# A change to a kernel

A Trainium2 kernel in raw Bass. Each change is traced through the code before it is run; then its result is given, and at the end why.

## The inputs

From the reference program:

~~~python
kernel_name = 'mk_gnn_resnorm_d4_gnn_r16_9bc49c'
~~~

The reference program's inputs, by name, type and shape:

~~~text
x: float32 [3125, 128]
src: int32 [50000]
dst: int32 [50000]
edge_attr_128: float32 [50000, 128]
edge_weight: float32 [50000]
L0_gnn_W1: float32 [128, 128]
L0_gnn_b1: float32 [128]
L0_gnn_W2: float32 [128, 128]
L0_gnn_b2: float32 [128]
L0_gnn_W3: float32 [128, 128]
L0_gnn_b3: float32 [128]
L1_gnn_weight_l: float32 [128, 128]
L1_gnn_weight_r: float32 [128, 128]
L1_gnn_att: float32 [1, 4, 32]
L1_gnn_bias: float32 [128]
L2_gnn_W_f: float32 [384, 128]
L2_gnn_b_f: float32 [128]
L2_gnn_W_s: float32 [384, 128]
L2_gnn_b_s: float32 [128]
L3_gnn_conv_W: float32 [10, 128, 128]
L3_gnn_conv_b: float32 [10, 128]
L3_gnn_ln_g: float32 [10, 128]
L3_gnn_ln_b: float32 [10, 128]
L3_gnn_res_W: float32 [128, 128]
L3_gnn_res_b: float32 [128]
L3_gnn_res_g: float32 [128]
L3_gnn_res_beta: float32 [128]
~~~

## The kernel

This version passes the check below. Parts that the changes do not touch are left out, as marked.

~~~python
import numpy as np
import concourse.bass as bass
from concourse import mybir
F32 = mybir.dt.float32
I32 = mybir.dt.int32
BF16 = mybir.dt.bfloat16
F32R = mybir.dt.float32r
ALU = mybir.AluOpType
ACT = mybir.ActivationFunctionType
AX = mybir.AxisListType
N = 3125
E = 50000
D = 128
T = 125
NS = N // T
# ... lines 16 to 20 left out
ER = T
# ... lines 22 to 24 left out
def wait_alone(eng, c, sem, value):
    eng.wait_ge(sem, value)
    eng.sem_inc(c["ticks"], 1)
class Order:
    def __init__(self, eng, sem):
        self.eng, self.sem, self.n, self.base = eng, sem, 0, 0
    def link(self, ins):
        ins.then_inc(self.sem, 1)
        self.n += 1
        self.eng.wait_ge(self.sem, self.base + self.n)
class Semaphores:
    def __init__(self, nc):
        self.nc, self.taken, self.c, self.stages = nc, [], {}, 0
    def take(self, name):
        self.taken.append(self.nc.alloc_semaphore(name))
        return self.taken[-1]
# ... lines 41 to 49 left out
def dram_scratch(nc):
    return {
        "edges": nc.dram_tensor("edge_list", [E + 128, 4], F32).ap(),
# ... lines 53 to 58 stand in the diff
    }
def constants(g, o, c, ramp_i, ready):
    g.iota(ramp_i, [[1, 640]], base=0, channel_multiplier=0)
    g.iota(c["lane_i"][:, :], [[0, 1]], base=0, channel_multiplier=1)
    g.memset(c["ones"][:, :], 1.0)
    g.memset(c["ident"][:, :], 0.0)
# ... lines 65 to 81 left out
HELD = 2
# ... lines 83 to 88 left out
def edge_lanes(nc, c, d, x_src, x_dst, x_w, x, columns):
    from contextlib import ExitStack
    with ExitStack() as ctx:
        def sb(name, shape, dt=F32):
            return ctx.enter_context(nc.sbuf_tensor(name, shape, dt))
# ... lines 94 to 96 left out
        before = c["h_t"][0:ER, 2 * EC:3 * EC].bitcast(I32)
# ... lines 98 to 149 left out
        (s_ld, s_ls, s_lw, s_pad, s_el, s_st, s_lp, s_thr, s_self, s_mask, s_wp, s_v, s_bl, s_cn, s_sr, s_sz, s_ex, s_sm, s_of, s_sh, s_bg,
         s_lt, s_tab, s_p, s_lx, s_xt, s_xc, s_q, s_k) = (c["sems"].take("lanes_" + n) for n in names)
        s_gl = [c["sems"].take(f"lanes_gathered_{k}") for k in range(GC)]
        s_fix = c["sems"].take("lanes_made_local")
        block = ctx.enter_context(nc.Block(no_gpsimd_drain=True))
        @block.sync
        def _(sp):
# ... lines 157 to 161 left out
            sp.dma_start(d["edges"][E:E + 128, :], pad[:, :]).then_inc(s_st, 16)
            sp.wait_ge(s_el, 1)
            sp.wait_ge(s_wp, 2)
            for r in SPREAD:
                sp.dma_start(d["edges"][0:E, :].rearrange("(p c) w -> p (c w)", p=ER)[r, :], el[r, :, :].rearrange("p c w -> p (c w)")).then_inc(s_st, 16)
        @block.scalar
        def _(act):
            last = (slice(0, ER - 1 - (ER - 1) % 16), slice(ER - 1 - (ER - 1) % 16, ER - 1))
# ... lines 170 to 180 left out
            nc.scalar.activation(el[:, :, 3], qf[:, 0, :], ACT.Copy, scale=float(G)).then_inc(s_wp, 1)
# ... lines 182 to 246 left out
                t = nc.tensor.transpose(p_t[:, s // 4 % GC, s % 4, 0:T], xn[:, s, :], c["ident"][0:T, 0:T])
# ... lines 248 to 256 left out
                    m = nc.tensor.transpose(p_t[:, k, w, :], lanes[:, k, :, w], c["ident"][:, :])
# ... lines 258 to 323 left out
def build_adjacency(nc, c, d, stage, ly):
    from contextlib import ExitStack
    with ExitStack() as ctx:
        def sb(name, shape, dt=F32):
            return ctx.enter_context(nc.sbuf_tensor(name, shape, dt))
# ... lines 329 to 361 left out
         s_af, s_ao, s_t6, s_mb, s_mk, s_d, s_v, s_in, s_rt, s_n, s_t, s_c, s_po, s_of) = (c["sems"].take("build_" + n) for n in names)
        s_st = c["adj_stored"]
        units = [(b, j, u) for b in range(NSP) for j, u in enumerate(UNITS[b])]
        ends = [sum(len(UNITS[k]) for k in range(b + 1)) for b in range(NSP)]
        slot = [(b + NSP - HELD) % 2 for b in range(NSP)]
# ... lines 367 to 410 left out
        def _(dve):
# ... lines 412 to 448 left out
            for n, (b, j, u) in enumerate(units):
# ... lines 450 to 461 left out
                vec.tensor_tensor(cell[:, k, 0:m, :].rearrange("p q (s j) -> p q s j", j=G), marks[:, h % 2, at:at + m, :].unsqueeze(3).to_broadcast([128, m, NS, G]),
                                  members[:, h % 2, at:at + m, :].unsqueeze(2).to_broadcast([128, m, NS, G]), ALU.mult).then_inc(s_oh, 1)
                if n == PLACED_AT:
                    dve.wait_ge(s_xs, 1)
                    vec.tensor_scalar(c["extra_cells"][:, :], xps[:, 0:UO], float(NS * G), float(NS * G * (HELD * GB - 1)), ALU.mult, ALU.add)
                    vec.tensor_scalar(c["extra_column"][:, :], xps[0:1, 0:UO], float(G), float(G * (HELD * GB - 1)), ALU.mult, ALU.add).then_inc(s_xp, 1)
                    vec.tensor_scalar(steps[:, :], c["ramp"][0:1, 0:UO], float(EL), float(EL), ALU.mult, ALU.add).then_inc(s_xv, 1)
                if n == LISTED_AT:
# ... lines 470 to 473 left out
                    vec.tensor_scalar(c["extra_first"][:, :], steps[:, :], float(E), None, ALU.min).then_inc(s_xl, 1)
# ... lines 475 to 490 left out
        def _(pe):
            pe.wait_ge(s_p, 2)
            pe.sem_inc(s_omm, 1)
# ... lines 494 to 531 left out
            nc.tensor.transpose(p_r, c["dinv_n"][:, :], c["ident"][0:T, 0:T]).then_inc(s_t, 1)
        @block.scalar
        def _(act):
            act.sem_inc(s_oc, 1)
# ... lines 536 to 555 left out
            for n, (b, j, u) in enumerate(units):
                act.wait_ge(s_mm, n + 1)
                if b >= 2 and j == 0:
                    act.wait_ge(s_st[slot[b]], b // 2 * 16)
# ... lines 560 to 575 left out
        def _(sp):
# ... lines 577 to 580 left out
            sp.sem_inc(s_of, 16)
            with sp.Fori(lo, hi) as i:
                e0 = sp.value_load(c["extra_first"][0:1, bass.ds(i, 1)], min_val=0, max_val=E)
                sp.dma_start(more[0:EL, bass.ds(i, 1), :].rearrange("p o w -> p (o w)"), d["edges"][bass.ds(e0, EL), :]).then_inc(s_of, 16)
                sp.sem_inc(s_om, 16)
            sp.sem_inc(s_om, 16)
            with sp.Fori(hi, total) as i:
                e0 = sp.value_load(c["extra_first"][0:1, bass.ds(i, 1)], min_val=0, max_val=E)
                sp.dma_start(more[0:EL, bass.ds(i, 1), :].rearrange("p o w -> p (o w)"), d["edges"][bass.ds(e0, EL), :]).then_inc(s_om, 16)
            for b in range(NSP):
                sp.wait_ge(s_blk, b + 1)
                first = ORDER[b] * BW
                sp.dma_start(c["degree_parts"][0:NS, first:first + BW], stage[T:T + 1, slot[b], :, :]).then_inc(s_dg, 16)
                sp.dma_start(d["adj"][ORDER[b]], stage[:, slot[b], :, :]).then_inc(s_st[slot[b]], 16)
            sp.wait_ge(s_dg, NSP * 16)
def shared_tensors(nc):
    def sb(name, shape, dt=F32):
        return nc.alloc_sbuf_tensor(name, shape, dt)
    return {
        "sems": Semaphores(nc),
# ... lines 601 to 608 stand in the diff
    }
CW = 500
COLS = [(k, min(CW, N - k)) for k in range(0, N, CW)]
NB = len(COLS) - 1
EPS = 1e-5
NEG = -float(2 ** 100)
# ... lines 615 to 618 left out
    def sb(name, shape, dt=F32):
        return stack.enter_context(nc.sbuf_tensor(name, shape, dt))
# ... lines 621 to 623 left out
NU = -(-E // 128)
UTL = -(-NU // 128)
FULL = E // 128 - 128 * (UTL - 1)
LAST = E - 128 * (E // 128)
PQ = 4
FILLERS = 6
KP = NU + NS - 1
KP += -KP % 32
NPB = KP // PQ
# ... lines 633 to 638 stand in the diff
        self.nc, self.c, self.d, self.x_src, self.x_dst = nc, c, d, x_src, x_dst
        whole = sb("unit_nodes_i", [128, 2, UTL, 128], I32)
        self.floats = sb("unit_nodes", [128, 2, UTL, 128])
        self.src_i, self.dst_i, self.src_f, self.dst_f = whole[:, 0, :, :], whole[:, 1, :, :], self.floats[:, 0, :, :], self.floats[:, 1, :, :]
        self.lanes = sb("unit_of_lane", [128, UTL])
        self.ends_i = sb("tile_ends_i", [128, NS - 1], I32)
        self.ends = sb("tile_ends", [128, NS - 1])
        self.below = sb("units_below", [128, UTL, NS - 1])
# ... lines 647 to 652 stand in the diff
        self.step = sb("next_lane", [128, 2, 128])
        self.edge = sb("far_lane", [128, 2, 128])
        self.differs = whole.ap().rearrange("p k t e -> p (k t e)")[:, 0:2 * KP].bitcast(F32).rearrange("p (k e) -> p k e", k=2)
        self.breaks = self.work[0:KC, :].rearrange("p (w a e) -> p w a e", w=4, a=4)
        self.broken = self.floats.ap().rearrange("p k t e -> p (k t e)")[0:KC, :].bitcast(BF16).rearrange("k (w a e) -> k w a e", w=4, a=4)
        self.ps = pb("path_psum", [128, 3, 512])
# ... lines 659 to 661 left out
        (self.s_ls, self.s_ld, self.s_pad, self.s_rm, self.s_p, self.s_v, self.s_bl, self.s_cn, self.s_ps, self.s_gr, self.s_pk, self.s_sf, self.s_pr,
         self.s_pd, self.s_dl, self.s_tr, self.s_tc, self.s_st, self.s_sh, self.s_nb, self.s_bm, self.s_bt, self.s_bs, self.s_ba, self.s_bc, self.s_pt) = (
            c["sems"].take("path_" + n) for n in names)
        self.o = None
    def loads(self, act):
        cut, mid = 128 * 128 * (UTL - 1), 128 * (E // 128)
        act.wait_ge(self.s_pad, 1)
        for row, x, sem in ((self.dst_i, self.x_dst, self.s_ld), (self.src_i, self.x_src, self.s_ls)):
            act.dma_start(row[:, 0:UTL - 1, :], x[0:cut].rearrange("(t p e) -> p t e", p=128, e=128)).then_inc(sem, 16)
            act.dma_start(row[0:FULL, UTL - 1, :], x[cut:mid].rearrange("(p e) -> p e", e=128)).then_inc(sem, 16)
# ... lines 672 to 684 stand in the diff
        g.memset(self.dst_i[:, UTL - 1, :], OUTSIDE)
        o.link(g.memset(self.src_i[:, UTL - 1, :], 0))
        pool.sem_inc(self.s_pad, 1)
        o.link(g.iota(self.ends_i[:, :], [[T, NS - 1]], base=T, channel_multiplier=0))
        for t in range(UTL):
# ... lines 690 to 693 left out
        for w, by in enumerate((1, -1)):
# ... lines 695 to 699 left out
        o.link(g.affine_select(out=by_head[:, :], in_=by_head[:, :], compare_op=ALU.is_ge, fill=0.0, base=0,
                               pattern=[[-HF, HEADS]], channel_multiplier=1))
        o.link(g.affine_select(out=by_head[:, :], in_=by_head[:, :], compare_op=ALU.is_ge, fill=0.0, base=HF - 1,
                               pattern=[[HF, HEADS]], channel_multiplier=-1))
        pool.wait_ge(self.s_ls, 48)
        g.tensor_copy(self.src_f[:, :, :], self.src_i[:, :, :]).then_inc(self.s_sf, 1)
    def tensor(self, pe, n):
        nc, c, ps = self.nc, self.c, self.ps
# ... lines 708 to 713 left out
        if n == 3:
            pe.wait_ge(self.s_ps, 1)
            nc.tensor.matmul(ps[:, 1, 0:KP], c["ones"][0:NS - 1, :], self.passed[:, :], start=True, stop=True).then_inc(self.s_gr, 1)
# ... lines 717 to 725 left out
        if n == 7:
            pe.wait_ge(self.s_dl, 2)
            for a in range(4):
                m = nc.tensor.transpose(ps[0:KC, 1, a * 128:(a + 1) * 128], c["pair_dst"][:, a * KC:(a + 1) * KC], c["ident"][:, :])
            m.then_inc(self.s_tr, 1)
            pe.wait_ge(self.s_sh, 1)
            for w, k in enumerate((2, 0)):
                nc.tensor.matmul(ps[:, k, 0:KP], self.step[:, w, :], c["pair_dst"][:, :], start=True, stop=False)
                o, i = ((1, KP), (0, KP - 1)) if w == 0 else ((0, KP - 1), (1, KP))
                m = nc.tensor.matmul(ps[:, k, o[0]:o[1]], self.edge[:, w, :], c["pair_dst"][:, i[0]:i[1]], start=False, stop=True)
            m.then_inc(self.s_nb, 1)
# ... lines 737 to 742 stand in the diff
            m.then_inc(self.s_bt, 1)
        if n == 11:
            pe.wait_ge(self.s_bs, 1)
            pe.wait_ge(self.s_ba, 8)
            for w, e in ((0, 127), (1, 0)):
                for a in range(4):
                    m = nc.tensor.matmul(turned[0:1, w, a, 0:KC], self.breaks[:, 2 + w, a, e:e + 1], c["ident"][0:KC, 0:KC], start=True, stop=True)
            m.then_inc(self.s_pt, 1)
    def vector(self, dve, n):
        c, ps, vec, breaks = self.c, self.ps, self.nc.vector, self.breaks
# ... lines 753 to 761 left out
        if n == 2:
            dve.wait_ge(self.s_cn, 1)
            self.o.link(vec.scalar_tensor_tensor(self.after[:, :], c["lane"][0:NS - 1, 0:1], 1.0, ps[0:NS - 1, 0, 0:1], ALU.add, ALU.add))
            vec.tensor_scalar(self.passed[:, :], c["ramp"][0:NS - 1, 0:KP], self.after[:, 0:1], None, ALU.is_ge).then_inc(self.s_ps, 1)
        if n == 4:
            dve.wait_ge(self.s_gr, 1)
            self.o.link(vec.tensor_tensor(self.unit[:, :], c["ramp"][:, 0:KP], ps[:, 1, 0:KP], ALU.subtract))
            for t in range(UTL):
# ... lines 770 to 783 stand in the diff
            dve.wait_ge(self.s_nb, 1)
            for w, k in enumerate((2, 0)):
# ... lines 786 to 791 stand in the diff
                vec.tensor_tensor_scan(breaks[:, 2, a, :], breaks[:, 0, a, :], breaks[:, 0, a, :], 0.0, ALU.min, ALU.min).then_inc(self.s_ba, 1)
                vec.tensor_tensor_scan(breaks[:, 3, a, ::-1], breaks[:, 1, a, ::-1], breaks[:, 1, a, ::-1], 0.0, ALU.min, ALU.min).then_inc(self.s_ba, 1)
            dve.wait_ge(self.s_ba, 8)
            vec.tensor_copy(self.broken[:, :, :, :], breaks[:, :, :, :]).then_inc(self.s_bc, 1)
        if n == 12:
            dve.wait_ge(self.s_pt, 1)
            vec.tensor_copy(c["lane_passes"][0:1, :, :].rearrange("o w (a k) -> o w a k", a=4), turned[0:1, :, :, 0:KC])
# ... lines 799 to 806 left out
class Layers:
    def __init__(self, nc, c, ctx, tag, weights, vectors, norm, ring=None):
        sb, _ = scope(nc, ctx)
        self.c, self.tag, self.norm, self.weights, self.vectors = c, tag, norm, weights, vectors
        self.held = 0 if ring is None else HELD
        self.L = L = len(weights)
# ... lines 813 to 821 left out
    def take_weights(self):
        self.s_w = self.c["sems"].take(self.tag + "_weights_loaded")
    def take(self):
        self.s_a = [self.c["sems"].take(f"{self.tag}_adjacency_loaded_{k}") for k in range(2)]
    def make_ring(self, nc, ctx):
        sb, _ = scope(nc, ctx)
        self.ring = sb(self.tag + "_adjacency", [128, 2, NS, BW])
        self.take()
        self.s_first = [self.c["sems"].take(f"{self.tag}_first_adjacency_loaded_{k}") for k in range(FIRST_PARTS)]
        self.loads = 0
    def load(self, sp, d, n):
        sp.dma_start(self.ring[:, n % 2, :, :], d["adj"][n % NSP]).then_inc(self.s_a[n % 2], 16)
    def load_layer(self, eng, l):
        eng.dma_start(self.w[:, l, :], self.weights[l]).then_inc(self.s_w, 16)
        for r, v in enumerate(self.vectors):
            eng.dma_start(self.rows[r * self.L + l:r * self.L + l + 1, :], v[l].unsqueeze(0)).then_inc(self.s_w, 16)
# ... lines 838 to 840 left out
    def begin_ring(self, eng, d):
        for k, sem in enumerate(self.s_first):
            part = slice(k * NS // FIRST_PARTS, (k + 1) * NS // FIRST_PARTS)
            eng.dma_start(self.ring[:, 0, part, :], d["adj"][0][:, part, :]).then_inc(sem, 16)
# ... lines 845 to 851 left out
class NormTail:
    def __init__(self, nc, c, ctx, tag, other, work):
        sb, _ = scope(nc, ctx)
# ... lines 855 to 858 left out
        (self.s_t, self.s_c, self.s_sq, self.s_vr, self.s_ln, self.s_dv, self.s_o, self.s_e) = (c["sems"].take(f"{tag}_{n}") for n in (
# ... lines 860 to 892 left out
class NormHead:
    def __init__(self, nc, c, tag):
        self.nc, self.c = nc, c
        (self.s_t, self.s_c, self.s_sq, self.s_vr, self.s_ln, self.s_dv, self.s_o) = (c["sems"].take(f"{tag}_{n}") for n in (
# ... lines 897 to 934 left out
        sb, _ = scope(nc, ctx)
# ... lines 936 to 942 left out
        (self.s_t, self.s_tt, self.s_m, self.s_c, self.s_sq, self.s_v, self.s_ln, self.s_dv, self.s_o) = (c["sems"].take(f"out_{n}") for n in (
            "sum_ready", "tiles_turned", "features_summed", "tiles_centred", "squares_ready", "squares_summed", "log_ready", "deviation_ready", "tiles_scaled"))
        self.s_st = [c["sems"].take(f"out_stored_{k}") for k in range(2)]
# ... lines 946 to 976 left out
        vec = self.nc.vector
# ... lines 978 to 997 left out
class TablesTail:
    def __init__(self, nc, c, d, ctx, norm, weights, rows, room, path):
        sb, _ = scope(nc, ctx)
# ... lines 1001 to 1004 left out
        self.room = room[0:T, 0:NS * D].rearrange("r (s f) -> r s f", s=NS)
        self.s_w, self.s_m, self.s_p, self.s_r, self.s_c = (c["sems"].take("gat_" + n) for n in (
            "weights_loaded", "tiles_multiplied", "parts_ready", "rest_ready", "sources_copied"))
        self.s_st = [c["sems"].take(f"gat_sources_stored_{k}") for k in range(2)]
    def use(self, ps):
        self.target, self.source = ps[0:T, 0, :, :], ps[0:T, 1, :, :]
    def load(self, eng):
        for k, w in enumerate(self.weights):
            eng.dma_start(self.w[:, k * D:(k + 1) * D], w).then_inc(self.s_w, 16)
# ... lines 1014 to 1019 left out
        for t, ps in enumerate((self.target, self.source)):
# ... lines 1021 to 1051 left out
        sb, pb = scope(nc, ctx)
# ... lines 1053 to 1056 left out
        self.ps = pb("identity_psum", [128, 512])
        (self.s_y, self.s_sq, self.s_vr, self.s_ln, self.s_dv, self.s_nm, self.s_o, self.s_x) = (c["sems"].take("identity_" + n) for n in (
            "multiplied", "squares_ready", "variance_ready", "log_ready", "deviation_ready", "normed", "out", "added"))
# ... lines 1060 to 1112 left out
def gcn_layers(nc, c, d, ly, tail, path=None, branch=None, nodes=None, tables=None, head=None):
    from contextlib import ExitStack
    L, tag, norm, w, ring, nv = ly.L, ly.tag, ly.norm, ly.w, ly.ring, ly.nv
    depth = L if branch is None else L - 1
    with ExitStack() as ctx:
        sb, pb = scope(nc, ctx)
# ... lines 1119 to 1138 left out
            c["sems"].take(f"{tag}_{n}") for n in names)
        s_mr, s_lo = c["sems"].take(f"{tag}_mean_weights_ready"), c["sems"].take(f"{tag}_squares_split")
# ... lines 1141 to 1183 left out
            nc.tensor.transpose(vp[:, 0:nv * L], ly.rows[:, :], c["ident"][0:nv * L, 0:nv * L]).then_inc(s_vt, 1)
# ... lines 1185 to 1307 left out
        def _(dve):
# ... lines 1309 to 1312 left out
            if head is None:
                dve.wait_ge(ly.s_w, ly.loads)
# ... lines 1315 to 1317 left out
            if norm:
# ... lines 1319 to 1322 left out
                vec.tensor_tensor(w[:, :, :], w[:, :, :], wm[:, 1, :].unsqueeze(2).to_broadcast([128, L, D]), ALU.subtract).then_inc(s_cs, 1)
                dve.wait_ge(s_vt, 1)
                vec.tensor_copy(vecs[:, :], vp[:, 0:nv * L]).then_inc(s_cs, 1)
            else:
                dve.wait_ge(s_vt, 1)
                vec.tensor_copy(vecs[:, :], vp[:, 0:nv * L]).then_inc(s_vec, 1)
            def scale(l, b):
# ... lines 1330 to 1332 left out
                vec.tensor_tensor(h[l % 2][:, s0:s0 + k, :], hp[0:T, m % 2, 0:k, :],
                                  c["dinv_n"][:, s0:s0 + k].unsqueeze(2).to_broadcast([T, k, D]), ALU.mult).then_inc(s_hs, 1)
            for b in range(NSP):
                if head is not None:
                    if b == 0:
# ... lines 1338 to 1340 left out
                        vec.tensor_tensor(vecs[:, 0:L], vecs[:, 0:L], vp[:, BIAS:BIAS + L], ALU.subtract).then_inc(s_vec, 1)
# ... lines 1342 to 1384 left out
def four(nc, eng, table, b, top):
    return nc.values_load_multi_w_load_instructions(
        table[0:1, b * PQ:(b + 1) * PQ], engines=(eng.engine,), min_val=0, max_val=top,
        skip_runtime_bounds_check_because="a pair's tile is a count of NS - 1 comparisons, its unit the pair's place less that count")[1]
SB = 16
NSB = KP // SB
# ... lines 1391 to 1397 stand in the diff
        sb, pb = scope(nc, ctx)
        HW = HF + 1
        SW = HEADS * HW
        L = PQ * 128
        NL = HEADS * SB
        att_c = sb("att_column", [128, 1])
        att_bd = c["att_by_head"]
        first = sb("superblock_first_node", [T, NSB])
# ... lines 1406 to 1411 stand in the diff
        far = sb("node_distance", [128, PQ, T])
        oh = sb("att_node_onehot", [128, 4, PQ, T])
        low = sb("score_terms_sloped", [128, 2, L])
        u = sb("score_terms", [128, 3, L])
# ... lines 1416 to 1438 left out
        names = ("inputs_loaded", "passes_ready", "att_ready", "first_spread", "first_ready", "sums_cleared", "onehot_t", "distance", "onehot",
                 "terms_sum", "terms_sloped", "terms", "scores", "scores_copied", "scores_turned", "max_so_far", "lane_max", "ends_turned", "ends_copied", "ends_run", "beside",
                 "change", "change_guarded", "side_turned", "side_copied", "left_max", "max", "less_max", "share", "share_spread", "scale",
# ... lines 1442 to 1448 stand in the diff
        def at(i, t):
            s, r = divmod(i - PER_SB - t, PER_SB)
            return s if r == 0 and 0 <= s < NSB else None
        LATE, AHEAD = NPB + 2 - BEHIND, 2
        def sums(b):
# ... lines 1454 to 1477 stand in the diff
                    if s >= 3:
                        sp.wait_ge(s_d, s - 2)
# ... lines 1480 to 1489 stand in the diff
                sp.wait_ge(s_bk[s % 3], 16 * HEADS * (s // 3 + 1))
# ... lines 1491 to 1499 stand in the diff
                    o = p_z[:, b % 2, q * 128:(q + 1) * 128]
                    nc.tensor.matmul(o, xj[:, b % HOLD, q, :], c["ident"][:, :], start=True, stop=False, is_transpose=True)
                    for p in range(PARTS):
                        m = nc.tensor.matmul(o, rows[:, p, bass.ds(tile[q], 1), :].rearrange("r o f -> r (o f)"), oht[:, b % 2, q * 128:(q + 1) * 128],
# ... lines 1504 to 1514 left out
            def turn_scores(s):
# ... lines 1516 to 1518 left out
                nc.tensor.transpose(p_T, sc_e[:, :], c["ident"][:, :]).then_inc(s_T, 1)
            def turn_ends(s):
                pe.wait_ge(s_lt, s + 1)
                nc.tensor.matmul(p_r[:, 0:NL], lane_top[:, 127:128], c["ident"][0:NL, 0:NL], start=True, stop=True)
                nc.tensor.matmul(p_r[:, NL:2 * NL], lane_top[:, 0:1], c["ident"][0:NL, 0:NL], start=True, stop=True).then_inc(s_r, 1)
# ... lines 1524 to 1528 left out
            def weights(s):
# ... lines 1530 to 1533 left out
                if s >= 1:
                    pe.wait_ge(s_wc, PER_SB * s)
                    pe.wait_ge(s_msg, PER_SB * s)
                nc.tensor.transpose(p_w[:, 0:NL], wt[:, :], c["ident"][0:NL, 0:NL]).then_inc(s_w, 1)
# ... lines 1538 to 1543 left out
            def scatter(b):
                pe.wait_ge(s_msg, b + 1)
# ... lines 1546 to 1554 left out
            nc.tensor.matmul(p_x[0:T, 0:NSB], c["ones"][0:1, 0:T], c["pair_dst"][0:1, 0:KP:SB], start=True, stop=True).then_inc(s_fs, 1)
# ... lines 1556 to 1575 left out
        def _(act):
            nc.scalar.preload_act_table_set(LOG_EXP)
            def copy_weights(b):
                act.wait_ge(s_w, b // PER_SB + 1)
                if b >= 1:
                    act.wait_ge(s_msg, b)
# ... lines 1582 to 1602 left out
            def copy_scores(s):
                act.wait_ge(s_s, PER_SB * (s + 1))
# ... lines 1605 to 1619 left out
            def exponents(s):
                act.wait_ge(s_d, s + 1)
                if s >= 1:
                    act.wait_ge(s_w, s)
# ... lines 1624 to 1644 left out
        def _(dve):
# ... lines 1646 to 1650 left out
                i = vec.tensor_copy(passes[:, :, w, :, o:o + SB], c["lane_passes"][0:1, w, :].rearrange("o (s j) -> o s j", j=SB).unsqueeze(2).to_broadcast([1, NSB, HEADS, SB]))
# ... lines 1652 to 1659 left out
            def onehots_t(b):
                dve.wait_ge(s_dr[b % 4], 16 * (b // 4 + 1))
                if b >= 2:
                    dve.wait_ge(s_z, b - 1)
                vec.tensor_scalar(oht[:, b % 2, :], dr[0:T, b % 4, :], c["lane"][0:T, 0:1], None, ALU.is_equal).then_inc(s_oht, 1)
# ... lines 1665 to 1707 left out
            def carried(s):
# ... lines 1709 to 1711 left out
                vec.scalar_tensor_tensor(scale[:, :], p_k, first[:, s:s + 1], others[:, s:s + 1].to_broadcast([T, HEADS]), ALU.mult, ALU.add).then_inc(s_sl, 1)
            def message(b):
                dve.wait_ge(s_wc, b + 1)
                r = b % PER_SB * PQ
                spread = p_w[:, 0:NL].rearrange("p (h j) -> p j h", h=HEADS)[:, r:r + PQ, :]
# ... lines 1717 to 1723 stand in the diff
                if carries:
                    dve.wait_ge(s_sl, s + 1)
                    dve.wait_ge(s_O, PQ * b)
                    for w in range(2):
                        heads = acc[:, w, bass.ds(tile[0], 1), :].rearrange("r o (h f) -> r (o h) f", h=HEADS)
                        vec.tensor_tensor(heads, heads, scale[:, :].unsqueeze(2).to_broadcast([T, HEADS, HW]), ALU.mult).then_inc(s_rs, 1)
# ... lines 1730 to 1737 left out
            for i in range(NPB + BEHIND + 1):
# ... lines 1739 to 1750 left out
                if i > BEHIND:
                    merge(i - BEHIND - 1)
                if at(i, 2) is not None:
                    maxima(at(i, 2))
class Bridge:
    def __init__(self, nc, c, ctx):
        sb, _ = scope(nc, ctx)
# ... lines 1758 to 1765 stand in the diff
        eng.dma_start(self.bias[:, 0:D], b_f.unsqueeze(0).to_broadcast([T, D])).then_inc(self.s_w, 16)
# ... lines 1767 to 1773 stand in the diff
    with ExitStack() as ctx:
        sb, pb = scope(nc, ctx)
        HW, W, NG_ = HF + 1, 2 * D, len(GROUPS)
        near, wide = room
# ... lines 1778 to 1781 left out
        xj = near[:, 0:4 * PQ * W].rearrange("p (k q f) -> p k q f", k=4, q=PQ)
        e_n = sb("edge_features", [128, 4, PQ, D])
        e_t = sb("edge_features_t", [128, 2, PQ * 128])
        dr = sb("gate_node_rows", [128, 4, PQ * 128], BF16)
# ... lines 1786 to 1815 left out
        (s_e, s_sg, s_si, s_y, s_tt, s_t, s_c, s_sq, s_vr, s_l1, s_dv, s_o, s_mt, s_ms, s_sc, s_p0, s_r, s_p1, s_p2) = (
            c["sems"].take("bridge_" + n) for n in names)
        s_st = [c["sems"].take(f"bridge_sources_stored_{k}") for k in range(4)]
# ... lines 1819 to 1821 left out
        (s_w, s_wn, s_cl, s_oh, s_oht, s_eT, s_et, s_z, s_zr, s_ab, s_ex, s_ln, s_sp, s_gt, s_msg, s_A, s_O, s_fin, s_pl, s_fp) = (
            c["sems"].take("gate_" + n) for n in names)
        s_g = [c["sems"].take(f"gate_sources_gathered_{k}") for k in range(4)]
        s_ed = [c["sems"].take(f"gate_edges_loaded_{k}") for k in range(4)]
        s_dr = [c["sems"].take(f"gate_node_rows_loaded_{k}") for k in range(4)]
# ... lines 1827 to 1829 left out
        def store(queue, g):
            s0, n = GROUPS[g]
            queue.wait_ge(s_sc, g + 1)
            for r in SPREAD:
                queue.dma_start(d["p_src"][s0 * T:(s0 + n) * T, :].rearrange("(s r) f -> r s f", r=T)[r, :, :], stage[g % 4][r, 0:n, :]).then_inc(s_st[g % 4], 16)
        @block.gpsimd
# ... lines 1836 to 1841 stand in the diff
                if b >= 4:
# ... lines 1843 to 1849 stand in the diff
                c0, n = SPANS[j]
                pool.wait_ge(s_O, PQ * (DONE[j] + 1))
# ... lines 1852 to 1854 left out
        def _(sp):
            def edges(b):
                k = b % 4
                if b >= 4:
                    sp.wait_ge(s_oht, b - 3)
                sp.dma_start(dr[:, k, :], d["pair_dst"][b * PQ:(b + 1) * PQ, :].rearrange("k e -> (k e)").unsqueeze(0).to_broadcast([128, PQ * 128])
                             ).then_inc(s_dr[k], 16)
# ... lines 1862 to 1864 left out
                for q in range(PQ):
                    sp.dma_start(e_n[:, k, q, :], ea[bass.ds(first[q], 128), :]).then_inc(s_ed[k], 16)
            sp.dma_start(we[:, 0:D], w_f[2 * D:3 * D, :]).then_inc(s_w, 16)
            sp.dma_start(we[:, D:W], w_s[2 * D:3 * D, :]).then_inc(s_w, 16)
# ... lines 1869 to 1876 left out
            sp.wait_ge(ly.s_w, ly.loads)
            for b in range(NPB - 4, NPB):
                sp.wait_ge(s_ed[b % 4], 16 * PQ * (b // 4 + 1))
                sp.wait_ge(s_dr[b % 4], 16 * (b // 4 + 1))
        @block.tensor
        def _(pe):
# ... lines 1883 to 1888 left out
                    m = nc.tensor.transpose(p_t[:, k, 0:T], y[:, g % 2, k, :], c["ident"][0:T, 0:T])
# ... lines 1890 to 1910 left out
            def targets(g):
# ... lines 1912 to 1917 left out
                for k in range(n):
                    m = nc.tensor.matmul(p_tgt[g % 2][:, k, :], c["x_t"][:, (s0 + k) * T:(s0 + k + 1) * T], br.w[:, 0, :], start=True, stop=True)
                m.then_inc(s_mt, 1)
            def transposes(b):
                pe.wait_ge(s_ed[b % 4], 16 * PQ * (b // 4 + 1))
                if b >= 1:
                    pe.wait_ge(s_et, b)
                for q in range(PQ):
# ... lines 1926 to 1932 stand in the diff
                    pe.wait_ge(s_p2, b + 1)
                if b in (1, 2):
                    pe.wait_ge(s_r, NG_ - 2 + b)
                if b >= CORES:
                    pe.wait_ge(s_msg, b - CORES + 1)
# ... lines 1938 to 1944 left out
            def keep_busy(n):
                pe.wait_ge(s_et, NPB)
                for _ in range(n):
                    nc.tensor.matmul(p_e[:, :], rows[:, 0, 0, 0:128], rows[:, 0, 1:3, :].rearrange("r s f -> r (s f)"), start=True, stop=True)
            def scatter(b):
                pe.wait_ge(s_msg, b + 1)
# ... lines 1951 to 1956 left out
            for i in range(NG_ + 2):
# ... lines 1958 to 1961 left out
                if i == 2:
                    pe.wait_ge(br.s_n, 2)
# ... lines 1964 to 2046 left out
        def _(dve):
            vec = nc.vector
            vec.memset(eps[:, :], EPS).then_inc(s_e, 1)
            def normed(g):
# ... lines 2051 to 2058 left out
                vec.tensor_tensor(y[:, g % 2, 0:n, :].rearrange("r s (h f) -> r (s h) f", h=HEADS), a[:, :, :, 0:HF].rearrange("r s h f -> r (s h) f"),
                                  inv[:, g % 2, 0:n, :].rearrange("r s h -> r (s h)").unsqueeze(2).to_broadcast([T, n * HEADS, HF]), ALU.mult).then_inc(s_y, 1)
# ... lines 2061 to 2087 left out
            def copy_places(b):
# ... lines 2089 to 2091 left out
                vec.tensor_copy(places[:, 0:n], c["pair_dst"][:, b * PQ:b * PQ + n]).then_inc(s_pl, 1)
            def onehots(b):
                dve.wait_ge(s_dr[b % 4], 16 * (b // 4 + 1))
                if b >= 2:
                    dve.wait_ge(s_z, b - 1)
                vec.tensor_scalar(oht[:, b % 2, :], dr[0:T, b % 4, :], c["lane"][0:T, 0:1], None, ALU.is_equal).then_inc(s_oht, 1)
# ... lines 2098 to 2101 left out
                vec.tensor_tensor(oh[:, b % 4, :, :], c["ramp"][:, 0:T].unsqueeze(1).to_broadcast([128, PQ, T]),
                                  place.unsqueeze(2).to_broadcast([128, PQ, T]), ALU.is_equal).then_inc(s_oh, 1)
            def add(b):
                dve.wait_ge(s_z, b + 1)
                dve.wait_ge(s_g[b % 4], 16 * PQ * (b // 4 + 1))
                if b >= 2:
                    dve.wait_ge(s_sp, b - 1)
                vec.tensor_tensor(z[:, b % 2, :, :], core_of(b), xj[:, b % 4, :, :], ALU.add).then_inc(s_zr, 1)
            def softplus(b):
                dve.wait_ge(s_ln, b + 1)
                if b >= 1:
                    dve.wait_ge(s_msg, b)
                vec.scalar_tensor_tensor(sp_[:, :, :], z[:, b % 2, :, :], 0.0, core_of(b), ALU.max, ALU.add).then_inc(s_sp, 1)
            def message(b):
# ... lines 2116 to 2119 left out
                vec.tensor_tensor(msg[:, b % 2, :, :], gate_of(b), sp_[:, :, D:W], ALU.mult).then_inc(s_msg, 1)
# ... lines 2121 to 2135 left out
            for i in range(NG_ + 3):
# ... lines 2137 to 2140 left out
                if i == 0:
                    dve.wait_ge(br.s_w, br.LOADS)
                    vec.tensor_scalar(br.w[:, :, 0:D], br.w[:, :, 0:D], -1.0, None, ALU.mult).then_inc(br.s_n, 1)
                    vec.tensor_scalar(br.bias[:, 0:D], br.bias[:, 0:D], -1.0, None, ALU.mult).then_inc(br.s_n, 1)
                if i == 3:
                    dve.wait_ge(br.s_n, 2)
# ... lines 2147 to 2150 left out
                if i == 3:
                    dve.wait_ge(s_w, 32)
# ... lines 2153 to 2181 left out
def graph_network(nc, a, out):
    from contextlib import ExitStack
    c = shared_tensors(nc)
    c["sems"].begin(c)
    d = dram_scratch(nc)
    c["adj_stored"] = [c["sems"].take(f"adjacency_columns_stored_{k}") for k in range(2)]
    c["dinv_loaded"], c["dinv_stored"] = c["sems"].take("dinv_loaded"), c["sems"].take("dinv_stored")
    L = a["L3_gnn_conv_W"].shape[0]
# ... lines 2190 to 2193 left out
    near = middle.enter_context(nc.sbuf_tensor("near_room", [128, PARTS * NS * D // 2], F32))
    rows = near[0:T, :].bitcast(BF16).rearrange("r (p s f) -> r p s f", p=PARTS, s=NS)
    with ExitStack() as held:
        sb, _ = scope(nc, held)
# ... lines 2198 to 2215 left out
        gcn_layers(nc, c, d, ly, norm, path=path, tables=TablesTail(nc, c, d, held, norm, (a["L1_gnn_weight_l"], a["L1_gnn_weight_r"]), rows, near, path))
    c["sems"].end()
    wf, ws = a["L2_gnn_W_f"], a["L2_gnn_W_s"]
    with middle:
        sb, _ = scope(nc, middle)
        wide = sb("wide_room", [128, 2 * NS * HEADS * (HF + 1)])
# ... lines 2222 to 2228 stand in the diff
    c["sems"].end()
    with layers as ctx:
        lz.make_ring(nc, ctx)
        branch = Residual(nc, c, ctx, L)
# ... lines 2233 to 2255 left out
~~~

## The check

Each version is built for the chip and then run in the instruction-level simulator with its race detector on. The run must end, and the outputs must be finite and agree with the reference within bounds. A version can fail by a data race, a semaphore race, a deadlock, NaN or inf, wrong values, a read of memory that it has not written, or a refusal by the build. The simulator fills memory that was never written with NaN and refuses most reads of bytes that still belong to an earlier tile.

## Change 1, to the kernel above

~~~diff
--- before.py
+++ after.py
@@ -53,6 +53,7 @@
         "adj": nc.dram_tensor("adjacency", [NSP, 128, NS, BW], F32).ap(),
         "dinv": nc.dram_tensor("dinv_row", [N], F32).ap(),
         "h_r": nc.dram_tensor("gat_source_rows", [N, D], F32).ap(),
+        "pair_src": nc.dram_tensor("pair_src_lanes", [128, KP], I32).ap(),
         "pair_dst": nc.dram_tensor("pair_dst_rows", [KP, 128], BF16).ap(),
         "breaks": nc.dram_tensor("segment_break_rows", [4, KP, 128], BF16).ap(),
         "p_src": nc.dram_tensor("gate_source_rows", [N, 2 * D], F32).ap(),
@@ -601,8 +602,8 @@
         "ramp": sb("ramp", [128, 640]),
         "lane_i": sb("lane_i", [128, 1], I32), "lane": sb("lane", [128, 1]),
         "ones": sb("ones", [128, 128]), "ident": sb("ident", [128, 128]), "mean_w": sb("mean_w", [128, 128]), "center_w": sb("center_w", [128, 128]),
-        "pair_src": sb("pair_src", [128, KP], I32), "pair_dst": sb("pair_dst_local", [128, KP]),
-        "lane_passes": sb("pair_passes", [1, 2, KP]), "pair_tile": sb("pair_tile", [1, KP], I32), "pair_node": sb("pair_first_node_i", [1, KP], I32), "pair_edge": sb("pair_first_edge", [1, KP], I32),
+        "unit_src": sb("unit_src", [128, KP], I32), "pair_dst": sb("pair_dst_local", [128, KP]),
+        "lane_passes": sb("pair_passes", [1, 2, KP]), "pair_words": sb("pair_words", [65, KP], I32), "pair_node": sb("pair_first_node_i", [1, KP], I32), "pair_edge": sb("pair_first_edge", [1, KP], I32),
         "att_by_head": sb("att_by_head", [128, HEADS]),
         "dinv_n": sb("dinv_nodes", [T, NS]), "dinv_b": sb("dinv_all", [128, N]),
         "x_t": sb("x_t", [128, N]), "h_t": sb("h_t", [128, N]),
@@ -633,6 +634,9 @@
 LAYERS_AT = 20
 KC = KP // 4
 OUTSIDE = 4000
+UNITS_HELD = 48
+UNITS_GATHERED = NU + 1
+LANDED_BEHIND = 6
 class EdgePath:
     def __init__(self, nc, c, d, ctx, x_src, x_dst, room):
         sb, pb = scope(nc, ctx)
@@ -647,6 +651,8 @@
         self.after = sb("pairs_up_to_tile", [NS - 1, 1])
         self.unit, self.shift = (room[:, NS * D + k * KP:NS * D + (k + 1) * KP] for k in range(2))
         self.passed = room[0:NS - 1, NS * D + 2 * KP:NS * D + 3 * KP]
+        self.turns = room[32:33, NS * D + 2 * KP:NS * D + 3 * KP]
+        self.pair_src = self.unit.bitcast(I32)
         self.work = sb("path_work", [128, 16 * 128])
         self.pick = self.work[:, 0:UTL * KP].rearrange("p (t k) -> p t k", t=UTL)
         self.dstt = sb("pair_dst_turned", [KC, 4, 128], BF16)
@@ -672,13 +678,15 @@
             act.dma_start(row[FULL:FULL + 1, UTL - 1, 0:LAST], x[mid:E].unsqueeze(0)).then_inc(sem, 16)
     def stores(self, act, n):
         if n == 9:
+            act.wait_ge(self.s_dl, 2)
+            act.dma_start(self.d["pair_src"], self.pair_src[:, :]).then_inc(self.s_st, 16)
             act.wait_ge(self.s_tc, 1)
             act.dma_start(self.d["pair_dst"].rearrange("(a k) e -> k a e", a=4), self.dstt[:, :, :]).then_inc(self.s_st, 16)
         if n == 11:
             act.wait_ge(self.s_bc, 1)
             act.dma_start(self.d["breaks"].rearrange("w (a k) e -> k w a e", a=4), self.broken[:, :, :, :]).then_inc(self.s_st, 16)
         if n == 13:
-            act.wait_ge(self.s_st, 32)
+            act.wait_ge(self.s_st, 48)
     def pool(self, pool):
         g = self.nc.gpsimd
         o = Order(pool, self.s_p)
@@ -737,6 +745,8 @@
         if n == 9:
             pe.wait_ge(self.s_tc, 1)
             pe.wait_ge(self.s_bm, 2)
+            for t in range(UTL):
+                nc.tensor.transpose(ps[:, 0, t * 128:(t + 1) * 128], self.src_f[:, t, :], c["ident"][:, :])
             for w in range(2):
                 for a in range(4):
                     m = nc.tensor.transpose(turned[:, w, a, :], self.differs[:, w, a * KC:(a + 1) * KC], c["ident"][:, :])
@@ -770,14 +780,19 @@
                 i = vec.tensor_scalar(self.pick[:, t, :], self.unit[:, :], self.lanes[:, t:t + 1], None, ALU.is_equal)
             i.then_inc(self.s_pk, 1)
             vec.tensor_scalar(self.shift[:, :], ps[:, 1, 0:KP], float(T), None, ALU.mult)
-            vec.tensor_copy(c["pair_tile"][:, :], ps[0:1, 1, 0:KP])
+            vec.tensor_copy(c["pair_words"][0:1, :], ps[0:1, 1, 0:KP])
             vec.tensor_scalar(c["pair_node"][:, :], ps[0:1, 1, 0:KP], float(T), None, ALU.mult)
-            self.o.link(vec.tensor_scalar(c["pair_edge"][:, :], self.unit[0:1, :], 128.0, None, ALU.mult))
+            vec.tensor_scalar(c["pair_edge"][:, :], self.unit[0:1, :], 128.0, None, ALU.mult)
+            vec.tensor_scalar(c["pair_words"][64:65, :], self.unit[64:65, :], 1.0 + LANDED_BEHIND, None, ALU.add)
+            self.o.link(vec.tensor_scalar(self.turns[:, :], self.unit[32:33, :], float(UNITS_HELD), None, ALU.is_ge))
+            for k in range(2, (UNITS_GATHERED - 1) // UNITS_HELD + 1):
+                self.o.link(vec.scalar_tensor_tensor(self.turns[:, :], self.unit[32:33, :], float(k * UNITS_HELD), self.turns[:, :], ALU.is_ge, ALU.add))
+            self.o.link(vec.scalar_tensor_tensor(c["pair_words"][32:33, :], self.turns[:, :], -float(UNITS_HELD), self.unit[32:33, :], ALU.mult, ALU.add))
         if n == 6:
             dve.wait_ge(self.s_pd, 1)
             vec.tensor_tensor(c["pair_dst"][:, :], ps[:, 2, 0:KP], self.shift[:, :], ALU.subtract).then_inc(self.s_dl, 1)
             dve.wait_ge(self.s_pr, 1)
-            vec.tensor_copy(c["pair_src"][:, :], ps[:, 0, 0:KP]).then_inc(self.s_dl, 1)
+            vec.tensor_copy(self.pair_src[:, :], ps[:, 0, 0:KP]).then_inc(self.s_dl, 1)
         if n == 8:
             dve.wait_ge(self.s_tr, 1)
             vec.tensor_copy(self.dstt[:, :, :].rearrange("k a e -> k (a e)"), ps[0:KC, 1, :]).then_inc(self.s_tc, 1)
@@ -786,6 +801,7 @@
                 vec.tensor_tensor(self.differs[:, w, :], ps[:, k, 0:KP], c["pair_dst"][:, :], ALU.not_equal).then_inc(self.s_bm, 1)
         if n == 10:
             dve.wait_ge(self.s_bt, 1)
+            vec.tensor_copy(c["unit_src"][:, 0:UNITS_GATHERED], ps[:, 0, 0:UNITS_GATHERED])
             vec.tensor_scalar(breaks[:, 0:2, :, :].rearrange("k w a e -> k w (a e)"), ps[0:KC, 1:3, :], NEG, None, ALU.mult).then_inc(self.s_bs, 1)
             dve.wait_ge(self.s_bs, 1)
             for a in range(4):
@@ -1391,7 +1407,7 @@
 PER_SB = SB // PQ
 BEHIND = PER_SB + 4
 BRIDGE_AT = 30
-HOLD = BEHIND + 6
+HOLD = BEHIND + 3
 def attention(nc, c, d, att, rows, acc, meanwhile):
     from contextlib import ExitStack
     with ExitStack() as ctx:
@@ -1406,6 +1422,7 @@
         others = sb("superblock_other_nodes", [T, NSB])
         breaks = sb("lane_breaks", [NL, 3, 4, 128], BF16)
         passes = sb("lane_passes", [1, NSB, 2, HEADS, SB + 1], BF16)
+        held = sb("unit_rows", [128, UNITS_HELD, D])
         xj = sb("source_rows", [128, HOLD, PQ, D])
         dr = sb("att_node_rows", [128, 4, L], BF16)
         oht = sb("att_node_onehot_t", [T, 2, L], BF16)
@@ -1442,7 +1459,9 @@
                  "weights_by_lane", "weights", "weights_copied", "messages", "pair_sums", "rescaled", "node_sums", "halves_added")
         (s_in, s_ps, s_at, s_fs, s_fr, s_cl, s_oht, s_far, s_oh, s_z, s_lo, s_u, s_s, s_sc, s_T, s_up, s_lt, s_r, s_rc, s_rn, s_bd,
          s_fl, s_dp, s_c, s_cc, s_hf, s_tp, s_d, s_k, s_kk, s_sl, s_x, s_w, s_wc, s_msg, s_A, s_rs, s_O, s_hv) = (c["sems"].take("att_" + n) for n in names)
-        s_g = [c["sems"].take(f"att_sources_gathered_{k}") for k in range(HOLD)]
+        s_gi = c["sems"].take("att_gathers_issued")
+        s_g = [c["sems"].take(f"att_unit_gathered_{k}") for k in range(LANDED_BEHIND + 2)]
+        s_cp = [c["sems"].take(f"att_sources_copied_{k}") for k in range(HOLD)]
         s_dr = [c["sems"].take(f"att_node_rows_loaded_{k}") for k in range(4)]
         s_bk = [c["sems"].take(f"att_breaks_loaded_{k}") for k in range(3)]
         block = ctx.enter_context(nc.Block(no_gpsimd_drain=True))
@@ -1454,24 +1473,42 @@
             return p_z if b >= LATE and (b - LATE) % 2 == 0 else p_a
         @block.gpsimd
         def _(pool):
-            for b in range(NPB):
-                if b >= HOLD:
-                    pool.wait_ge(s_msg, b - HOLD + 1)
-                for q in range(PQ):
-                    pool.indirect_dma_start(xj[:, b % HOLD, q, :], None, d["h_r"],
-                                            bass.IndirectOffsetOnAxis(ap=c["pair_src"][:, b * PQ + q:b * PQ + q + 1], axis=0)).then_inc(s_g[b % HOLD], 16)
-            for b in range(NPB - HOLD, NPB):
-                pool.wait_ge(s_g[b % HOLD], 16 * PQ * (b // HOLD + 1))
+            def landed(u):
+                pool.wait_ge(s_g[u % len(s_g)], 16 * (u // len(s_g) + 1))
+            for u in range(UNITS_GATHERED):
+                if u >= LANDED_BEHIND:
+                    landed(u - LANDED_BEHIND)
+                done = (u + PQ - UNITS_HELD + NS - 1) // PQ - 1
+                if u % PQ == 0 and done >= 0:
+                    pool.wait_ge(s_cp[done % HOLD], 16 * PQ * (done // HOLD + 1))
+                pool.indirect_dma_start(held[:, u % UNITS_HELD, :], None, d["h_r"], bass.IndirectOffsetOnAxis(ap=c["unit_src"][:, u:u + 1], axis=0),
+                                        engine_sem=s_gi).then_inc(s_g[u % len(s_g)], 16)
+            for u in range(UNITS_GATHERED, UNITS_GATHERED + LANDED_BEHIND):
+                landed(u - LANDED_BEHIND)
+                pool.sem_inc(s_gi, 1)
             for s0, n in GROUPS:
                 pool.wait_ge(s_O, min(NU + s0 + n, KP))
                 nc.gpsimd.tensor_tensor(acc[:, 0, s0:s0 + n, :], acc[:, 0, s0:s0 + n, :], acc[:, 1, s0:s0 + n, :], ALU.add).then_inc(s_hv, 1)
             pool.wait_ge(s_hv, len(GROUPS))
         @block.sync
         def _(sp):
+            def node_rows(b):
+                if b >= 4:
+                    sp.wait_ge(s_oht, b - 3)
+                sp.dma_start(dr[:, b % 4, :], d["pair_dst"][b * PQ:(b + 1) * PQ, :].rearrange("k e -> (k e)").unsqueeze(0).to_broadcast([128, L])
+                             ).then_inc(s_dr[b % 4], 16)
+            def copies(b):
+                slot = four(nc, sp, c["pair_words"][32:33, :], b, UNITS_HELD - 1)
+                last = sp.value_load(c["pair_words"][64:65, b * PQ + PQ - 1:b * PQ + PQ], min_val=1, max_val=UNITS_GATHERED + LANDED_BEHIND)
+                if b >= HOLD:
+                    sp.wait_ge(s_msg, b - HOLD + 1)
+                sp.wait_ge(s_gi, last)
+                for q in range(PQ):
+                    sp.dma_start(xj[:, b % HOLD, q, :], held[:, bass.ds(slot[q], 1), :].rearrange("e o f -> e (o f)")).then_inc(s_cp[b % HOLD], 16)
             with nc.allow_non_contiguous_dma(reason="one value to a partition"):
                 sp.dma_start(att_c[:, :], att.rearrange("o h f -> (h f) o")).then_inc(s_in, 16)
             for b in range(NPB):
-                k, s = b % 4, b // PER_SB
+                s = b // PER_SB
                 if b == BRIDGE_AT:
                     meanwhile(sp)
                 if b % PER_SB == 0:
@@ -1480,10 +1517,12 @@
                     for h in range(HEADS):
                         sp.dma_start(breaks[h * SB:(h + 1) * SB, s % 3, :, :], d["breaks"][:, s * SB:(s + 1) * SB, :].rearrange("w j e -> j w e")
                                      ).then_inc(s_bk[s % 3], 16)
-                if b >= 4:
-                    sp.wait_ge(s_oht, b - 3)
-                sp.dma_start(dr[:, k, :], d["pair_dst"][b * PQ:(b + 1) * PQ, :].rearrange("k e -> (k e)").unsqueeze(0).to_broadcast([128, L])
-                             ).then_inc(s_dr[k], 16)
+                if b == 0:
+                    node_rows(0)
+                    node_rows(1)
+                if b + 2 < NPB:
+                    node_rows(b + 2)
+                copies(b)
             for b in range(NPB - 4, NPB):
                 sp.wait_ge(s_dr[b % 4], 16 * (b // 4 + 1))
             for s in range(NSB - 3, NSB):
@@ -1491,9 +1530,9 @@
         @block.tensor
         def _(pe):
             def terms(b):
-                tile = four(nc, pe, c["pair_tile"], b, NS - 1)
+                tile = four(nc, pe, c["pair_words"][0:1, :], b, NS - 1)
                 pe.wait_ge(s_oht, b + 1)
-                pe.wait_ge(s_g[b % HOLD], 16 * PQ * (b // HOLD + 1))
+                pe.wait_ge(s_cp[b % HOLD], 16 * PQ * (b // HOLD + 1))
                 if b >= 2:
                     pe.wait_ge(s_u, b - 1)
                 for q in range(PQ):
@@ -1717,7 +1756,7 @@
                 vec.tensor_tensor(msg[:, b % 2, :, :, 0:HF], xj[:, b % HOLD, :, :].rearrange("p q (h f) -> p q h f", h=HEADS),
                                   spread.unsqueeze(3).to_broadcast([128, PQ, HEADS, HF]), ALU.mult).then_inc(s_msg, 1)
             def merge(b):
-                tile = four(nc, dve, c["pair_tile"], b, NS - 1)
+                tile = four(nc, dve, c["pair_words"][0:1, :], b, NS - 1)
                 s = b // PER_SB
                 dve.wait_ge(s_A, b + 1)
                 carries = b % PER_SB == 0 and b
@@ -1758,8 +1797,9 @@
         self.w = sb("gate_node_weights", [128, 2, 2 * D])
         self.bias = sb("gate_bias", [T, 2 * D])
         self.att_bias = sb("attention_bias", [128, 1])
+        self.pair_src = sb("gate_pair_src", [128, KP], I32)
         self.s_w, self.s_n = (c["sems"].take("bridge_" + n) for n in ("weights_loaded", "weights_negated"))
-    def load(self, eng, nc, w_f, w_s, b_f, b_s, att_bias):
+    def load(self, eng, nc, w_f, w_s, b_f, b_s, att_bias, pair_src):
         for t in range(2):
             eng.dma_start(self.w[:, t, 0:D], w_f[t * D:(t + 1) * D, :]).then_inc(self.s_w, 16)
             eng.dma_start(self.w[:, t, D:2 * D], w_s[t * D:(t + 1) * D, :]).then_inc(self.s_w, 16)
@@ -1767,7 +1807,8 @@
         eng.dma_start(self.bias[:, D:2 * D], b_s.unsqueeze(0).to_broadcast([T, D])).then_inc(self.s_w, 16)
         with nc.allow_non_contiguous_dma(reason="one value to a partition"):
             eng.dma_start(self.att_bias[:, :], att_bias.unsqueeze(1)).then_inc(self.s_w, 16)
-    LOADS = 16 * 7
+        eng.dma_start(self.pair_src[:, :], pair_src).then_inc(self.s_w, 16)
+    LOADS = 16 * 8
 GROUPS = [(s, min(4, NS - s)) for s in range(0, NS, 4)]
 def bridge_and_gate(nc, c, d, br, acc, rows, ea, w_f, w_s, ly, room):
     from contextlib import ExitStack
@@ -1836,6 +1877,7 @@
         def _(pool):
             pool.wait_ge(s_y, NG_)
             nc.gpsimd.memset(odd[:, :], 0.0).then_inc(s_cl, 1)
+            pool.wait_ge(br.s_w, br.LOADS)
             for k in range(4):
                 pool.wait_ge(s_st[k], 32 * len(range(k, NG_, 4)))
             for b in range(NPB):
@@ -1843,7 +1885,7 @@
                     pool.wait_ge(s_zr, b - 3)
                 for q in range(PQ):
                     pool.indirect_dma_start(xj[:, b % 4, q, :], None, d["p_src"],
-                                            bass.IndirectOffsetOnAxis(ap=c["pair_src"][:, b * PQ + q:b * PQ + q + 1], axis=0)).then_inc(s_g[b % 4], 16)
+                                            bass.IndirectOffsetOnAxis(ap=br.pair_src[:, b * PQ + q:b * PQ + q + 1], axis=0)).then_inc(s_g[b % 4], 16)
             for b in range(NPB - 4, NPB):
                 pool.wait_ge(s_g[b % 4], 16 * PQ * (b // 4 + 1))
             for j in range(NSP - 1):
@@ -1926,7 +1968,7 @@
                     m = nc.tensor.transpose(p_e[:, q * 128:(q + 1) * 128], e_n[:, b % 4, q, :], c["ident"][:, :])
                 m.then_inc(s_eT, 1)
             def core(b):
-                tile = four(nc, pe, c["pair_tile"], b, NS - 1)
+                tile = four(nc, pe, c["pair_words"][0:1, :], b, NS - 1)
                 pe.wait_ge(s_et, b + 1)
                 pe.wait_ge(s_oht, b + 1)
                 if b < NG_:
@@ -2222,7 +2264,7 @@
         acc = wide[0:T, :].rearrange("r (w s f) -> r w s f", w=2, s=NS)
         br = Bridge(nc, c, middle)
         attention(nc, c, d, a["L1_gnn_att"], rows, acc,
-                  lambda sp: br.load(sp, nc, wf, ws, a["L2_gnn_b_f"], a["L2_gnn_b_s"], a["L1_gnn_bias"]))
+                  lambda sp: br.load(sp, nc, wf, ws, a["L2_gnn_b_f"], a["L2_gnn_b_s"], a["L1_gnn_bias"], d["pair_src"]))
         target = sb("gate_target_rows", [T, PARTS, NS, 2 * D], BF16)
         lz.take_weights()
         bridge_and_gate(nc, c, d, br, acc, target, a["edge_attr_128"], wf, ws, lz, (near, wide))
~~~

### Trace

1. Hunks in order.
- DRAM `pair_src` [128, KP] I32 is added.
- SBUF `pair_src` becomes `unit_src`; `pair_tile` becomes `pair_words` [65, KP], rows 0, 32, 64.
- Constants: `UNITS_HELD` 48, `UNITS_GATHERED` NU+1, `LANDED_BEHIND` 6.
- `turns` lies on partition 32 over the columns of `passed`; `pair_src` aliases `unit`.
- Stage 9 stores `pair_src`; `s_st` is awaited at 48.
- Stage 9 on PE transposes `src_f` into `ps[:, 0]`.
- Stage 4 writes the three rows of `pair_words`; stage 6 writes `pair_src`; stage 10 copies `unit_src`.
- `HOLD` drops; `held` [128, 48, D] is added; semaphores `s_gi`, `s_g` (8), `s_cp` (HOLD).
- Pool gathers units into `held`; SP copies `held` to `xj`; PE awaits `s_cp`.
- Bridge reloads `pair_src`; `LOADS` 128; the gate's Pool awaits it.

2. Numbers. NS = 25, NU = 391, UTL = 4, LAST = 80, FULL = 390 − 384 = 6. KP = 415 padded to 416, KC = 104, NPB = 104. PER_SB = 4, BEHIND = 8, HOLD goes from 14 to 11. `UNITS_GATHERED` = 392. `unit[k]` = k − tile, tile in 0..24, so `unit[k]` ≥ k − 24. With all 24 boundaries passed at k = 415, the largest unit is 391, which fits 392 gathers.

3. Stage 4 words. `turns` counts `unit >= 48k` for k = 1..8, since `(391 // 48) + 1` = 9 ends the range. Unit 391: 8 turns, slot 391 − 384 = 7. Unit 47: slot 47. Unit 48: slot 0. Row 64 holds unit + 7, at most 398, equal to `max_val` 392 + 6. Both SBUF inputs of each `scalar_tensor_tensor` start on partition 32, so the same-start rule of the Trainium skill (VectorE: DVE Perf Modes) holds. Each dependent pair is linked by `self.o.link`. `unit` was written under a link earlier in the stage. `passed` occupies partitions 0..23, so partition 32 is disjoint from it.

4. Does stage 6 overwrite `unit` before its readers finish? All printed readers are DVE stage 4 instructions. The final `self.o.link` waits for the last of them before stage 6 starts. `shift` is the next column range and is not touched. The store on ACT follows `act.wait_ge(self.s_dl, 2)`, and the copy supplies the second increment. `s_st` now gets 16 + 16 + 16 = 48.

5. Bank 0 at stage 9. Its earlier readers are the stage 6 copy and the stage 8 `not_equal` with k = 0. Both sit on DVE before the second `s_bm` increment, and `pe.wait_ge(self.s_bm, 2)` precedes the new transposes. The transposes fill 4 × 128 = 512 fp32 columns, one bank. Column t·128 + p holds unit t·128 + p by lane, which matches `(t p e) -> p t e`. `s_bt` rides the last matmul, and the Trainium skill (TensorE: Matmul & The Clock Gate) states matmuls finish in program order, so stage 10's copy sees them. Stage 10 reads `ps[0:KC, 1:3, :]` as the turned data, so `turned` in stage 9 does not cover bank 0. The definition of `turned` is left out.

6. Is `src_f` still intact at stage 9? `broken` aliases `floats`, but it is written at the end of stage 10, after `dve.wait_ge(self.s_bt, 1)`. `differs` aliases `whole`, not `floats`. The PE wait on `s_sf` lies in left-out lines. Unit 391 is t = 3, p = 7, which was memset to 0 in `src_i`, a valid row index. Stage 11's PE writes follow `s_bs`, incremented by the DVE instruction after the `unit_src` copy; that ordering covers bank 0 should `turned` reach it. Columns 392..415 of `unit_src` are never read.

7. Gather semaphores. Unit u uses `s_g[u % 8]`. Before issuing u, Pool has awaited u − 6, hence u − 8 earlier, so one DMA is in flight per semaphore. u = 6 waits `s_g[0]` ≥ 16; u = 14 waits `s_g[0]` ≥ 32 for unit 8, issued at u = 8 after unit 0 had landed. The tail waits units 386..391, so every gather is consumed.

8. Does `s_gi >= unit + 7` imply the unit landed? The count reaches v + 1 with gather v = unit + 6, which Pool issues after `landed(unit)`. The tail adds 6 by `sem_inc`, each after a `landed` wait, to a total of 398. In the tail, gather 391 was issued before `landed(386)`; its engine increment could in principle trail the sequencer's `sem_inc`. A count of 392 needs 392 increments. Either all are gathers, meaning gather 391 issued after `landed(385)`, or one is a `sem_inc` after `landed(386)`. Unit 385 has landed in both cases, so the data order holds. Whether the detector accepts these mixed increments, and when `engine_sem` fires, rests on the builder; the Trainium skill does not say.

9. Slot reuse in `held`. For u % 4 == 0, `done` = (u − 20) // 4 − 1. u = 24 gives done 0; u = 48 gives 6; u = 388 gives 91. Gathers u..u+3 overwrite units up to u − 45. Pairs using such a unit have k ≤ u − 21. Batch `done` ends at pair u − 21: for u = 48, pair 27 covers unit 3 + 24. The bound is exact. Earlier batches were awaited at earlier u, one per group of four. All lanes of the runtime slice are therefore free.

10. Deadlock? Batch b needs gathers through index 4b + 3 + 6 = 4b + 9, in the group u = 4b + 8. That group needs done = b − 4, already issued by SP. `node_rows(b + 2)` waits `s_oht` ≥ b − 1, meaning `onehots_t(b − 2)`, which needs `s_z` ≥ b − 3, meaning `terms(b − 4)`, which needs copies b − 4. `copies(b)` waits `s_msg` ≥ b − 10, meaning message b − 11. With BEHIND = 8, the message lags its terms by about eight batches plus a small lead, so 11 leaves room. The DVE and PE loop bodies are left out; the printed `merge(i - BEHIND - 1)` agrees with that lag.

11. `s_cp` values. Batch b adds 64 to `s_cp[b % 11]`. Batch b + 11 is issued after `s_msg` ≥ b + 1, which follows PE's wait on batch b. Could Pool's wait for 64·(done // 11 + 1) come after the semaphore passed it? Batch done + 11 needs gathers to 4·done + 53, beyond u = 4·done + 24 where Pool waits, so it cannot. The removed final Pool waits on `xj` are matched by PE's `s_cp` wait for every b up to 103.

12. `dr` slots. Loads 0, 1, 2 at b = 0, then b + 2 up to 103; each batch loads once. Slot b % 4 is reused after `s_oht` ≥ b − 3, as before.

13. Bridge. The eighth load adds 16 to `s_w`, and DVE and Pool both wait the full 128. The DRAM source was stored under `s_st` ≥ 48 in an earlier block. The gate's gathers read `br.pair_src` only after that wait.

14. Space. `held` adds 24576 bytes, `xj` loses 3 × 2048 = 6144, `gate_pair_src` adds 1664. Attention grows by 20096 bytes per partition. Most allocations are left out, so the total cannot be formed. The cut in `HOLD`, the merged word rows and the aliasing into `room` all offset space.

15. Weighing. No certain fault appears in the printed lines. Possible ones, in order met: SBUF overflow at the build, the mixed increments on `s_gi`, and the reduced `HOLD`. The riskiest new access is the runtime-indexed read of `held`. It is closed by `sp.wait_ge(s_gi, last)` on one side and `pool.wait_ge(s_cp[done % HOLD], ...)` on the other. The forecast is a pass.

Verdict before the run: it passes the check (chance of passing: 62 in 100).

### Result

The version failed with a semaphore race.

~~~text
SemaphoreRace: SP (I-62950) waits for semaphore $142 att_gathers_issued >= 356, which can be met by Pool (I-7346) (incremented it to 353), Pool (I-7350) (incremented it to 354), Pool (I-7354) (incremented it to 355), Pool (I-7358) (incremented it to 356) and also by Pool (I-7346) (incremented it to 353), Pool (I-7350) (incremented it to 354), Pool (I-7513) (incremented it to 393), Pool (I-7515) (incremented it to 394): on hardware the wait may pass after either.
~~~

## Trying a fix

Step 8 names it: the tail's `pool.sem_inc(s_gi, 1)` can overtake `engine_sem=s_gi` increments. Here 393 and 394, the tail's first two, stand in for gather increments 355 and 356 at SP's wait for 356. The tail must follow all 392 gather increments; one Pool wait supplies that.

~~~diff
--- before.py
+++ after.py
@@ -1484,4 +1484,5 @@
                 pool.indirect_dma_start(held[:, u % UNITS_HELD, :], None, d["h_r"], bass.IndirectOffsetOnAxis(ap=c["unit_src"][:, u:u + 1], axis=0),
                                         engine_sem=s_gi).then_inc(s_g[u % len(s_g)], 16)
+            pool.wait_ge(s_gi, UNITS_GATHERED)
             for u in range(UNITS_GATHERED, UNITS_GATHERED + LANDED_BEHIND):
                 landed(u - LANDED_BEHIND)
~~~

The wait for 392 counts exactly the gathers' increments, so 393 to 398 come after everything that an SP wait up to 392 counts. It cannot hang by itself: no gather depends on the tail, and the last SP values still arrive after it. The build already passed, so space is settled. What remains is a second race that the first hid, in the runtime-indexed reads of `held` or the shorter `HOLD`; the slot bounds recount cleanly. Chance of passing: 84 in 100.

The patched version passed the check.

The run confirms that one Pool wait for all 392 gather increments removes the semaphore race, though the patched version was not run on a chip. It cures that fault by ordering the tail's increments after all those of the gathers, an order that the data itself did not need. Pool gives up starting the tail's `landed` waits and increments while a gather increment is outstanding. The forecast's doubts about the reads of `held` and about `HOLD` did not come true.

## Why change 1 failed

An increment that a wait did not count is harmless if it is ordered after that wait or after the increments counted. The Trainium skill (PSUM — Partial Sum Buffer) says a sequencer operation does not await the completion of earlier engine instructions. `s_gi` is new; before, PE awaited the gathers' own `s_g`.

By the code only the checker objects: whichever increments count, the unit had landed, provided a gather's increment does not precede its issue.

The trace in hindsight. Step 8 reached the place: "its engine increment could in principle trail the sequencer's `sem_inc`". It then showed that "the data order holds" and left open whether the detector accepts the mixed increments, yet the forecast was a pass. A wait that different increments can meet, with no order between them, is itself a failure, and no printed wait on `s_gi` stands on Pool before the tail. The step also tested only the count 392. The last `s_cp` wait, at u = 388 with done = 91, protects SP's waits up to batch 91 and leaves those of batches 92 to 102 exposed. Its closing remark, that the rules are silent here, is wrong in part: the PSUM page cited above says that an increment attached to an engine instruction fires on completion and that a sequencer's increment can come before it. Step 15 ranked the mixed increments as merely possible.

Step 11's "gathers to 4·done + 53" is the upper bound. The argument needs the lower one, 4·done + 47 − 24 + 6 = 4·done + 29, still beyond 4·done + 24, so its conclusion stands. Step 5's list of bank 0's earlier readers omits the stage 2 read of `ps[0:NS - 1, 0, 0:1]`. That read is also on DVE before the second `s_bm` increment, so the conclusion there stands too.

The other suspicions, SBUF space and the lower `HOLD`, remain unchanged in the patched version, which passed.

To carry over. When a change raises one semaphore both from engine instructions and from `sem_inc` on the same queue, check for each wait on it that a `sem_inc` the wait does not count is ordered after the wait or after the increments that it counts. A wait on the semaphore's full engine count before the first `sem_inc` is one way to get that order. An argument that the data is safe under either set of increments does not clear the semaphore race check.
